# A change to a kernel

A Trainium2 kernel in raw Bass. Each change is traced through the code before it is run; then its result is given, and at the end why.

## The inputs

From the reference program:

~~~python
kernel_name = 'mk_adj_resnorm_d2_adj_r2_8f942a'
_drawn_inputs = setup_inputs
def setup_inputs(seed: int=0):
    np.random.seed(seed)
    _w = jnp.asarray
    def _rec_inputs():
        import jax
        import jax.numpy as jnp
        _gk = jax.random.key(seed)
        x = -0.000929 + 1 * jax.random.normal(jax.random.fold_in(_gk, 1), (8192, 128), jnp.float32)
        _a = jax.random.bernoulli(jax.random.fold_in(_gk, 2), 0.000244141, (8192, 8192))
        _a = jnp.logical_or(_a, jnp.swapaxes(_a, -1, -2))
        _a = jnp.logical_or(_a, jnp.eye(8192, dtype=bool))
        _af = _a.astype(jnp.float32)
        adj = _af
        return (x, adj)
    x, adj = _rec_inputs()
    def _L0_gnn_setup():
        import jax, jax.numpy as jnp
        import numpy as np
        N = 4096
        F_IN = 128
        H = 2
        DH = 64
        NEG = -1000000000.0
        key = jax.random.key(seed)
        k1, k2, k3, k4, k5 = jax.random.split(key, 5)
        node_features = jax.random.normal(k1, (N, F_IN), dtype=jnp.float32)
        adj = (jax.random.uniform(k2, (N, N)) < 32.0 / N).astype(jnp.float32)
        adj = jnp.maximum(adj, jnp.eye(N, dtype=jnp.float32))
        W = jax.random.normal(k3, (H, F_IN, DH), dtype=jnp.float32) * 0.1
        a_self = jax.random.normal(k4, (H, DH), dtype=jnp.float32) * 0.1
        a_neigh = jax.random.normal(k5, (H, DH), dtype=jnp.float32) * 0.1
        bias = jnp.zeros((H * DH,), dtype=jnp.float32)
        return {'node_features': node_features, 'adj_matrix': adj, 'W': W, 'a_self': a_self, 'a_neigh': a_neigh, 'bias': bias}
    _L0_gnn_all = _L0_gnn_setup()
    _L0_gnn_in = {k: v for k, v in _L0_gnn_all.items() if k in ('W', 'a_self', 'a_neigh', 'bias')}
    del _L0_gnn_all
    def _L1_gnn_setup():
        import jax, jax.numpy as jnp
        import numpy as np
        N, D = (4096, 128)
        EDGE_PROB = 0.005
        COS_EPS = 1e-08
        key = jax.random.key(seed)
        kx, ka = jax.random.split(key)
        x = jax.random.normal(kx, (N, D), dtype=jnp.float32)
        adj = (jax.random.uniform(ka, (N, N)) < EDGE_PROB).astype(jnp.float32)
        return {'t': jnp.float32(0.0), 'x': x, 'adj': adj, 'alpha': jnp.float32(0.5), 'beta': jnp.float32(1.0)}
    _L1_gnn_all = _L1_gnn_setup()
    _L1_gnn_in = {k: v for k, v in _L1_gnn_all.items() if k in ('t', 'alpha', 'beta')}
    del _L1_gnn_all
    return {'x': x, 'adj': adj, 'L0_gnn_W': _L0_gnn_in['W'], 'L0_gnn_a_self': _L0_gnn_in['a_self'], 'L0_gnn_a_neigh': _L0_gnn_in['a_neigh'], 'L0_gnn_bias': _L0_gnn_in['bias'], 'L1_gnn_t': _L1_gnn_in['t'], 'L1_gnn_alpha': _L1_gnn_in['alpha'], 'L1_gnn_beta': _L1_gnn_in['beta']}
def setup_inputs(seed=0):
    import zlib
    import numpy as np
    out = dict(_drawn_inputs(seed))
    spreads = {'L0_gnn_bias': (0.0, 0.1)}
    factors = {}
    for name, (base, spread) in spreads.items():
        noise = np.random.default_rng([zlib.crc32(name.encode()), seed]).standard_normal(out[name].shape)
        drawn = base * np.exp(spread * noise) if base else spread * noise
        out[name] = jnp.asarray(drawn.astype(out[name].dtype))
    for name, factor in factors.items():
        out[name] = (out[name] * factor).astype(out[name].dtype)
    return out
~~~

## The kernel

This version passes the check below. Parts that the changes do not touch are left out, as marked.

~~~python
from contextlib import ExitStack
import concourse.bass as bass
from concourse import mybir
from concourse.alu_op_type import AluOpType as ALU
ACT = mybir.ActivationFunctionType
F32 = mybir.dt.float32
F16 = mybir.dt.float16
I32 = mybir.dt.int32
U32 = mybir.dt.uint32
BF16 = mybir.dt.bfloat16
AX_X = mybir.AxisListType.X
RMAX = bass.bass_isa.ReduceOp.max
P = 128
# ... lines 14 to 16 left out
def graph_layers_kernel(nc, x, adj, W, a_self, a_neigh, bias, t_in, alpha, beta, out):
    N, D = x.shape
    H, _, DH = W.shape
    NT = N // P
    GB = 4
    GW = GB * P
    NG = N // GW
    CJ = 4
    RING = 4
    CYC = CJ * RING
    TURNS = NT // CYC
    WC = D + H
    VC = 3 * WC + 1
    XC = 2 * D + 2
    DC = 2 * D
    AC = DC + D + 1
# ... lines 33 to 36 left out
    QT = 4
    NQ = NT // QT
# ... lines 39 to 42 left out
    SLOTS = 16
    ROW = D + 2
    OWN_ABS, OWN_IS, OWN_LIST = ROW, ROW + 1, ROW + 2 + SLOTS
    OWN = OWN_LIST + SLOTS
    LISTED = OWN - ROW
    THIRDS = 3
    SIZES = (4, 8, SLOTS)
    PARTS = 16
    NDQ = 4
# ... lines 52 to 59 left out
    scratch_own = nc.dram_tensor("scratch_own", (N, OWN), F32, kind="Internal").ap()
# ... lines 61 to 63 left out
    with ExitStack() as ctx:
        def sb(name, shape, dt):
            return ctx.enter_context(nc.sbuf_tensor(name, shape, dt))
        def sem(name):
            return ctx.enter_context(nc.semaphore(name))
        psum = ctx.enter_context(nc.psum_tensor("psum", [P, 8, 512], F32))
        ring = sb("ring", [P, RING, CJ, GW], F32)
        ring_bf = ring[:].bitcast(BF16).rearrange("p r t (w e) -> p r t w e", e=2)
        nodes = sb("nodes", [P, NT, ROW], F32)
# ... lines 73 to 80 left out
        rows = [piece.rearrange("p (b s c) -> p b s c", b=QT, s=SLOTS) for piece in
# ... lines 82 to 92 left out
        order_i = carve(NT, I32)
        node_ix = carve(NT, I32)
# ... lines 95 to 101 left out
        G = wide[:].rearrange("p (t c) -> p t c", c=WC)
# ... lines 103 to 113 left out
        ones32 = wide[:, rest:rest + P]
        own = [ring[:].rearrange("p r t w -> p (r t w)")[:, i * QT * OWN:(i + 1) * QT * OWN].rearrange(
# ... lines 116 to 120 left out
        xT = edge
        ta = sb("ta", [P, GB, D], F32)
        tb = sb("tb", [P, GB, D], F32)
# ... lines 124 to 128 left out
        own_ix, store_ix = (u_flat[:, i * THIRDS * QT:(i + 1) * THIRDS * QT].bitcast(U32).rearrange(
            "p (h c) -> p h c", h=THIRDS) for i in range(2))
        quotient = u_flat[:, 2 * THIRDS * QT:3 * THIRDS * QT].rearrange("p (h c) -> p h c", h=THIRDS)
        ident = sb("ident", [P, P], F32)
        Wx = sb("Wx", [P, WC], F32)
        zeros = sb("zeros", [P, VC + 1], BF16)
        ones16 = sb("ones16", [P, P], F16)
        bias_bc = sb("bias_bc", [P, D], F32)
        total_bc = sb("total_bc", [P, D], F32)
        a_bc = bias_bc
        deg = sb("deg", [P, NT], F32)
        norm2 = sb("norm2", [P, NT], F32)
# ... lines 141 to 161 stand in the diff
        mhalf = sb("mhalf", [P, GB], F32)
        x_in = [sem(f"x_in{k}") for k in range(4)]
# ... lines 164 to 167 left out
        chunk_in = [sem(f"chunk_in{s}") for s in range(RING)]
# ... lines 169 to 172 left out
        xT_ps = sem("xT_ps")
        xT_sb = sem("xT_sb")
# ... lines 175 to 180 stand in the diff
        eh_ready = sem("eh_ready")
        part_hi = sem("part_hi")
        rest1 = sem("rest1")
        part_mid = sem("part_mid")
        table_ready = sem("table_ready")
        scal_ready = sem("scal_ready")
        scal_exp = sem("scal_exp")
        sums_ready = sem("sums_ready")
# ... lines 189 to 208 left out
        unit_ps = sem("unit_ps")
        unit_hi_ready = sem("unit_hi_ready")
        unit_ready = sem("unit_ready")
        dx_f32 = sem("dx_f32")
        dx_hi_ready = sem("dx_hi_ready")
        dx_ready = sem("dx_ready")
# ... lines 215 to 218 left out
        edge_ready = sem("edge_ready")
        hi_ready = sem("hi_ready")
        lo_ready = sem("lo_ready")
        split_free = sem("split_free")
        acc_ready = sem("acc_ready")
        diff_summed = sem("diff_summed")
        u_free = sem("u_free")
        att_copied = sem("att_copied")
        out_ready = sem("out_ready")
        stored = sem("stored")
        row_free = sem("row_free")
        dis_ready = sem("dis_ready")
        dve_chain = sem("dve_chain")
        dve_chain1 = sem("dve_chain1")
        wait_carrier = sem("wait_carrier")
        pool_wait_carrier = sem("pool_wait_carrier")
# ... lines 235 to 243 stand in the diff
        coef_ready = sem("coef_ready")
        diag_ready = sem("diag_ready")
# ... lines 246 to 251 left out
        g_out = sem("g_out")
        g_stored = [sem(f"g_stored{i}") for i in range(THIRDS)]
# ... lines 254 to 260 stand in the diff
                else:
                    with engine.If(taken > sizes[0]):
                        choose(sizes[1:])
                    with engine.Else():
# ... lines 265 to 269 left out
        def _(sp):
            sp.dma_start(Wx[:, 0:D].rearrange("p (h d) -> p h d", h=H),
                         W.rearrange("h f d -> f h d")).then_inc(w_in, 16)
            sp.dma_start(a_bc[:], a_neigh.rearrange("h d -> (h d)").partition_broadcast(P)).then_inc(a_in, 16)
            sp.dma_start(alpha_t, alpha.rearrange("a b -> (a b)").partition_broadcast(P)).then_inc(ab_in, 16)
            sp.dma_start(beta_t, beta.rearrange("a b -> (a b)").partition_broadcast(P)).then_inc(ab_in, 16)
            for k in range(4):
                sp.dma_start(nodes[:, k * (NT // 4):(k + 1) * (NT // 4), 0:D], x_quarters[k]).then_inc(x_in[k], 16)
            sp.wait_ge(wx_ready, 1)
            sp.dma_start(bias_bc[:], bias.partition_broadcast(P)).then_inc(bias_in, 16)
            def load_chunks(layer):
                with sp.Fori(0, NG) as g:
                    with sp.Fori(0, TURNS) as turn:
                        for s in range(RING):
                            sp.wait_ge(chunk_free, layer * NG * TURNS * RING + (g * TURNS + turn) * RING + s + 1)
# ... lines 285 to 292 stand in the diff
                    for third in range(THIRDS):
                        sp.wait_ge(g_stored[third], (q3 + 1) * QT * 16)
                        sp.sem_inc(g_out_free, 1)
                sp.wait_ge(g_stored[0], (NQ // THIRDS + 1) * QT * 16)
                sp.sem_inc(g_out_free, 1)
            sp.nop()
        @block.gpsimd
        def _(pool):
# ... lines 301 to 303 left out
            pool.memset(ident[:], 0.0).then_inc(consts, 1)
            pool.wait_ge(consts, 4)
            pool.affine_select(out=ident[:], in_=ident[:], compare_op=ALU.not_equal, fill=1.0, base=0,
                               pattern=[[-1, P]], channel_multiplier=1).then_inc(consts, 1)
            pool.memset(bits[:], 0.0).then_inc(consts, 1)
            for r in range(BITS):
                pool.wait_ge(consts, 6 + r)
# ... lines 311 to 318 stand in the diff
                pool.tensor_tensor(rstd, var, mhalf[:, 0:GB], ALU.pow).then_inc(rstd_ready, 1)
# ... lines 320 to 332 stand in the diff
                        pool.wait_ge(unit_ps, q2 * 2 + 1)
                        pool.tensor_tensor(unit_f[b], nodes[:, tiles, 0:D],
                                           rnorm[:, tiles].unsqueeze(2).broadcast_to([P, QT, D]),
                                           ALU.mult).then_inc(unit_f32, 1)
                with pool.Fori(0, NG) as g:
# ... lines 338 to 340 left out
                    pool.dma_start(out_groups[g], tb[:]).then_inc(stored, 16)
                    pool.wait_ge(stored, g * 16 + 16)
# ... lines 343 to 373 stand in the diff
                def store(q, third):
                    pool.wait_ge(g_out, q + 1)
                    pool.sem_inc(pool_wait_carrier, 1)
                    for b in range(QT):
# ... lines 378 to 418 stand in the diff
                act.activation(V[:, tiles, WC:2 * WC], G[:, tiles, :], ACT.Copy).then_inc(part_mid, 1)
            with act.Fori(0, NG) as g:
                tiles = bass.ds(g * GB, GB)
                act.wait_ge(sums_ready, g + 1)
                act.wait_ge(words_used, g + 1)
                for b in range(GB):
                    act.activation(words[:, b, 0:NW], psum[:, GB + b, 0:NW], ACT.Copy).then_inc(words_free, 1)
                act.wait_ge(elu_in, g + 1)
                act.activation(tb[:], tb[:], ACT.Exp).then_inc(elu_exp, 1)
                act.wait_ge(rows_ready, g + 1)
                act.dma_start(scratch_groups[g], nodes[:, tiles, :]).then_inc(rows_stored, 16)
                act.dma_start(own_groups[g][:, :, 0:ROW], nodes[:, tiles, :]).then_inc(rows_stored, 16)
# ... lines 431 to 437 stand in the diff
                               scale=beta_scale).then_inc(score_exp, 1)
            with act.If(dense > 0):
                with act.Fori(0, NQ) as q:
                    tiles = bass.ds(q * QT, QT)
                    act.activation(xsplit[:, tiles, 0:D], nodes[:, tiles, 0:D], ACT.Copy,
                                   scale=SPLIT).then_inc(x1_hi, 1)
                with act.Fori(0, NQ // 2) as q2:
                    for b in range(2):
# ... lines 446 to 449 left out
                        act.wait_ge(unit_ps, q + 2)
# ... lines 451 to 453 left out
                with act.Fori(0, NG) as g:
                    with act.Fori(0, TURNS) as turn:
                        base = act.snap((g * TURNS + turn) * CYC)
                        for k in range(CYC):
                            exp_scores((k + 1) % SB, base + k + 1)
                            act.wait_ge(edge_ready, base + k + 2)
                            act.wait_ge(split_free, base + k + 1)
                            act.activation(edge_hi[:, k % NH, :], edge[:, k % NE, :], ACT.Copy).then_inc(hi_ready, 1)
                    act.wait_ge(diff_summed, g + 2)
                    act.wait_ge(u_free, g + 1)
                    act.activation(u[:, :, 0:D + 1], acc[:, :, DC:AC], ACT.Copy).then_inc(att_copied, 1)
            with act.Else():
                def near_weights(q, third, size):
# ... lines 467 to 470 left out
                    for d in range(PARTS):
                        act.wait_ge(diag_used, q * PARTS + d + 1)
                        for k in range(QT * size // PARTS):
                            b, s = divmod(d * (QT * size // PARTS) + k, size)
                            last = act.activation(diag[d % NDQ][:, k, :], ident[:], ACT.Copy,
                                                  scale=coef[third][:, b, 1 + s:2 + s])
                        last.then_inc(diag_ready, 1)
# ... lines 478 to 483 left out
        def _(pe):
            pe.sem_inc(chunk_free, RING)
            pe.sem_inc(sums_free, GB)
            pe.sem_inc(words_free, GB)
            pe.sem_inc(diag_used, NDQ)
            pe.sem_inc(near_read, THIRDS)
# ... lines 490 to 507 stand in the diff
                    pe.wait_ge(xT_sb, q2 * 2 + b + 1)
# ... lines 509 to 523 stand in the diff
                            pe.wait_ge(sums_free, g * GB + b + 1)
                            pe.wait_ge(words_free, g * GB + b + 1)
# ... lines 526 to 544 stand in the diff
                sweep(0, D, True)
                with pe.Fori(0, NQ) as q:
                    for t in range(QT):
                        for part in (0, D + 1):
                            nc.tensor.matmul(psum[:, 0, 0:D], ones16[:], xsplit[:, q * QT + t, part:part + D],
                                             start=False, stop=False, skip_group_check=True)
                sweep(0, D, False).then_inc(total_ps, 1)
                with pe.Fori(0, NQ // 2) as q2:
                    pe.wait_ge(unit_ready, q2 * 2 + 1)
                    for b in range(2):
                        pe.wait_ge(unit_f32, q2 * 2 + b + 1)
                        for t in range(QT):
                            last = nc.tensor.transpose(psum[:, GB + b, t * P:(t + 1) * P], unit_f[b][:, t, :], ident[:])
                        last.then_inc(unit_ps, 1)
                pe.wait_ge(unit_ready, NQ + 1)
                pe.wait_ge(dx_ready, NQ + 1)
                pe.wait_ge(total_read, 1)
                def scores(bank, tile, group):
# ... lines 563 to 566 left out
                    nc.tensor.matmul(psum[:, GB + bank, :], lo_j, hi_i, start=False, stop=True).then_inc(score_ps, 1)
                for n in range(AHEAD):
                    scores(n, n, 0)
                with pe.Fori(0, NG) as g:
# ... lines 571 to 574 left out
                    with pe.Fori(0, TURNS) as turn:
# ... lines 576 to 578 left out
                        for s in range(RING):
                            pe.wait_ge(chunk_in[s], (g * TURNS + turn + NG * TURNS + 1) * 16)
                            for t in range(CJ):
                                k = s * CJ + t
                                pe.wait_ge(edge_ready, base + k + 1)
# ... lines 584 to 591 left out
                                pe.wait_ge(lo_ready, base + k + 2)
                                for b in range(GB):
                                    w_hi = edge_hi[:, k % NH, b * P:(b + 1) * P]
                                    w_lo = edge_lo[:, k % NH, b * P:(b + 1) * P]
                                    first = nc.tensor.matmul(psum[:, b, DC:AC], w_hi, xsplit[:, j, 0:D + 1],
                                                             start=False, stop=False, skip_group_check=True)
                                    if t == CJ - 1 and b == 0:
                                        first.then_inc(chunk_free, 1)
                                    nc.tensor.matmul(psum[:, b, DC:DC + D], w_hi, xsplit[:, j, D + 1:2 * D + 1],
                                                     start=False, stop=False, skip_group_check=True)
                                    last = nc.tensor.matmul(psum[:, b, DC:AC], w_lo, xsplit[:, j, 0:D + 1],
                                                            start=False, stop=False, skip_group_check=True)
                                last.then_inc(split_free, 1)
                    for b in range(GB):
# ... lines 606 to 612 stand in the diff
                        nc.tensor.matmul(psum[:, 7, 0:D], ones32, nodes[:, q * QT + t, 0:D],
                                         start=False, stop=False, skip_group_check=True)
                sweep(7, D, False).then_inc(total32_ps, 1)
                pe.wait_ge(total32_read, 1)
                def near_sums(q, third, size):
                    pe.wait_ge(near_read, q + 1)
                    for d in range(PARTS):
                        pe.wait_ge(diag_ready, q * PARTS + d + 1)
                        for k in range(QT * size // PARTS):
                            b, s = divmod(d * (QT * size // PARTS) + k, size)
                            last = nc.tensor.matmul(psum[:, third, b * D:(b + 1) * D], diag[d % NDQ][:, k, :],
                                                    rows[third][:, b, s, 0:D], start=s == 0, stop=s == size - 1)
                        last.then_inc(diag_used, 1)
# ... lines 626 to 631 left out
        def _(dve):
# ... lines 633 to 644 left out
            def settled():
                dve.sem_inc(wait_carrier, 1)
            link = Chain(dve_chain)
            def per_tile(ap):
                return ap.unsqueeze(2).broadcast_to([P, GB, D])
# ... lines 650 to 655 stand in the diff
            dve.wait_ge(a_in, 16)
            link(v.tensor_tensor(ta[:, 0, :], Wx[:, 0:D], a_bc[:], ALU.mult))
            v.tensor_reduce(Wx[:, D:WC], ta[:, 0, :].rearrange("p (h d) -> p h d", h=H), AX_X,
                            ALU.add).then_inc(wx_ready, 1)
            dve.wait_ge(ab_in, 32)
            link(v.tensor_scalar(neg_beta, beta_t, -1.0, None, ALU.mult))
            v.tensor_scalar(beta_scale, beta_t, 1.0 / (SPLIT * SPLIT), None, ALU.mult)
            v.tensor_tensor(neg_abs, beta_t, neg_beta, ALU.min).then_inc(scal_ready, 1)
# ... lines 664 to 692 stand in the diff
            v.tensor_scalar(sig_s, sig, 1.0 / SPLIT, None, ALU.mult)
            v.tensor_scalar(neg_sig, sig, -1.0, None, ALU.mult)
            link(v.tensor_scalar(n_c0, c0, float(N), None, ALU.mult))
            FIRST = link.n
            def centre(y, link, done):
# ... lines 698 to 702 left out
                v.tensor_scalar(var, ss, 1.0 / D, LN_EPS, ALU.mult, ALU.add).then_inc(done, 1)
            def quotient_and_norm(g, tiles):
                dve.wait_ge(sums_ready, g + 1)
                v.tensor_scalar(counts_deg(tiles), psum[:, 0:GB, 3 * WC], 1.0, None, ALU.mult)
                for b in range(GB):
                    v.tensor_reduce(u[:, b, :], psum[:, b, 0:3 * WC].rearrange("p (k c) -> p c k", k=3), AX_X,
                                    ALU.add).then_inc(sums_free, 1)
# ... lines 710 to 716 left out
                v.tensor_scalar(tb[:], ta[:], 0.0, None, ALU.min).then_inc(elu_in, 1)
# ... lines 718 to 776 left out
            def dense_layer():
# ... lines 778 to 808 left out
                with dve.Fori(0, NG) as g:
                    with dve.Fori(0, TURNS) as turn:
# ... lines 811 to 821 left out
                        for k in range(CYC):
# ... lines 823 to 825 left out
                            v.tensor_tensor(edge_lo[:, k % NH, :], edge[:, k % NE, :], edge_hi[:, k % NH, :],
                                            ALU.subtract).then_inc(lo_ready, 1)
# ... lines 828 to 830 left out
                    v.tensor_reduce(ta[:], acc[:, :, 0:DC].rearrange("p b (k c) -> p b c k", k=2), AX_X,
                                    ALU.add).then_inc(diff_summed, 1)
                    dve.wait_ge(att_copied, g + 2)
# ... lines 834 to 837 left out
                    dve.wait_ge(row_free, g + 1)
                    v.tensor_tensor(tb[:], u[:, :, 0:D], all_tiles(total_bc[:]), ALU.add).then_inc(u_free, 1)
                    dve.wait_ge(u_free, g + 2)
                    link1(v.tensor_tensor(tb[:], tb[:], per_tile(nn), ALU.mult))
                    dve.wait_ge(diff_summed, g + 2)
                    link1(v.tensor_tensor(ta[:], ta[:], per_tile(mean), ALU.mult))
                    link1(v.tensor_tensor(ta[:], ta[:], tb[:], ALU.add))
                    link1(v.scalar_tensor_tensor(out=tc[:], in0=nodes[:, tiles, 0:D], scalar=neg_sig, in1=ta[:],
                                                op0=ALU.mult, op1=ALU.add))
                    centre(tc[:], link1, var_ready)
                    dve.wait_ge(rstd_ready, g + NG + 1)
                    v.tensor_tensor(tb[:], ta[:], per_tile(rstd), ALU.mult).then_inc(out_ready, 1)
# ... lines 850 to 857 stand in the diff
                    for b in range(QT):
                        near(v.tensor_tensor(prod[b % 2][:, 0:size, :], near_rows[:, b, 0:size, 0:D],
                                             mine[:, b, 0:D].unsqueeze(1).broadcast_to([P, size, D]), ALU.mult))
                        ins = v.tensor_reduce(cosine[:, b, 1:size + 1], prod[b % 2][:, 0:size, :], AX_X, ALU.add)
# ... lines 862 to 869 left out
                    taken = mine[:, :, OWN_IS:OWN_IS + size + 1]
# ... lines 871 to 888 left out
                def weigh(q, third, base):
                    reach = dve.value_load(due_i[0:1, bass.ds(q, 1)], min_val=16 * QT,
                                           max_val=16 * QT * SLOTS * (NQ // THIRDS + 1))
                    def quad(size):
                        dve.wait_ge(gathered[third], reach)
                        coefficients(q, third, base, size)
                    by_size(dve, q, quad)
                def finish(q, third, base):
# ... lines 897 to 903 left out
                    v.tensor_tensor(tc[:], ta[:], sums, ALU.add).then_inc(near_read, 1)
                    dve.wait_ge(near_read, q + THIRDS + 1)
                    centre(tc[:], near, g_var)
                    dve.wait_ge(g_out_free, q + 1)
                    v.tensor_copy(store_ix[:, third, :], node_ix[:, bass.ds(q * QT, QT)].bitcast(U32))
# ... lines 909 to 917 stand in the diff
                LINKS_AB = LINKS_A + LINKS_B
                weigh(0, 0, 0)
                with dve.Fori(0, NQ // THIRDS) as q3:
                    for third in range(THIRDS):
                        q = q3 * THIRDS + third
                        base = dve.snap(q * LINKS_AB + LINKS_A)
                        next_own((q + THIRDS) % NQ, third)
                        weigh(q + 1, (third + 1) % THIRDS, base)
# ... lines 926 to 931 stand in the diff
                tiles = bass.ds(g * GB, GB)
                link.start(dve.snap(g * LINKS0 + FIRST))
# ... lines 934 to 938 left out
                                ALU.min).then_inc(rows_ready, 1)
                dve.wait_ge(rows_ready, g + 1)
# ... lines 941 to 949 stand in the diff
                link(v.max(out=order[:, k:k + 8], in_=counts[:]))
                if k + 8 < NT:
                    link(v.match_replace(out=counts[:], in_to_replace=order[:, k:k + 8], in_values=counts[:],
                                         imm_value=0.0))
# ... lines 954 to 977 stand in the diff
                gathered_layer()
            dve.nop()
# ... lines 980 to 998 left out
~~~

## The check

Each version is built for the chip and then run in the instruction-level simulator with its race detector on. The run must end, and the outputs must be finite and agree with the reference within bounds. A version can fail by a data race, a semaphore race, a deadlock, NaN or inf, wrong values, a read of memory that it has not written, or a refusal by the build. The simulator fills memory that was never written with NaN and refuses most reads of bytes that still belong to an earlier tile.

## Change 1, to the kernel above

~~~diff
--- before.py
+++ after.py
@@ -141,21 +141,22 @@
         node_id = sb("node_id", [P, NT], F32)
         bits = sb("bits", [P, WPT], BF16)
         counts = sb("counts", [P, NT], F32)
-        longest = sb("longest", [P, NQ + 1], F32)
-        most = sb("most", [P, NQ + 1], F32)
-        steps = sb("steps", [P, NQ + 1], I32)
+        longest = sb("longest", [P, NT + 1], F32)
+        most = psum[:, 7, 0:NT + 1]
+        steps = sb("steps", [P, NT + 1], I32)
         due = sb("due", [P, NT], F32)
         due_i = sb("due_i", [P, NT], I32)
         degree = sb("degree", [P, NT], F32)
         node_q = sb("node_q", [P, GB], F32)
         sm = sb("sm", [P, 40], F32)
-        shorts = sm[:, 38:39]
+        peak = sm[:, 38:39]
         smax, negmax = sm[:, 0:H], sm[:, 2:2 + H]
         alpha_t, beta_t = sm[:, 4:5], sm[:, 5:6]
         neg_beta, neg_abs, c0 = sm[:, 6:7], sm[:, 7:8], sm[:, 8:9]
         beta_scale, sig, neg_sig, n_c0, sig_s = sm[:, 9:10], sm[:, 10:11], sm[:, 11:12], sm[:, 12:13], sm[:, 13:14]
         mean, ss, var, rstd, nn = (sm[:, 16 + 4 * i:20 + 4 * i] for i in range(5))
-        gmax = sm[:, 36:36 + H]
+        ones_k = ta[:, 1, :]
+        peaks = tb[:, 0, :]
         dx_f = (ta, tb)
         unit_f = (tc[:], u[:, :, 0:D])
         rden = sb("rden", [P, GB, H], F32)
@@ -175,6 +176,9 @@
         h_ps = sem("h_ps")
         h_sb = sem("h_sb")
         smax_ready = sem("smax_ready")
+        smax_turned = sem("smax_turned")
+        peaks_ready = sem("peaks_ready")
+        counts_turned = sem("counts_turned")
         gmax_ready = sem("gmax_ready")
         negmax_ready = sem("negmax_ready")
         e_ready = sem("e_ready")
@@ -235,9 +239,9 @@
         counted = sem("counted")
         counts_max = sem("counts_max")
         chosen = sem("chosen")
-        gather_start = sem("gather_start")
         gathered = [sem(f"gathered{i}") for i in range(THIRDS)]
-        own_in = [sem(f"own_in{b}") for b in range(QT)]
+        own_in = [[sem(f"own_in{i}_{b}") for b in range(QT)] for i in range(THIRDS)]
+        rows_clear = sem("rows_clear")
         own_ix_ready = sem("own_ix_ready")
         cos_ready = sem("cos_ready")
         cos_exp = sem("cos_exp")
@@ -254,7 +258,7 @@
         g_out_free = sem("g_out_free")
         acc = psum[:, 0:GB, :]
         def by_size(engine, q, quad):
-            taken = engine.value_load(steps[0:1, bass.ds(q, 1)], min_val=1, max_val=SLOTS)
+            taken = engine.value_load(steps[0:1, bass.ds(q * QT, 1)], min_val=1, max_val=SLOTS)
             def choose(sizes):
                 if len(sizes) == 1:
                     quad(sizes[0])
@@ -285,8 +289,10 @@
                             sp.dma_start(ring[:, s], adj_chunks[g, turn * RING + s]).then_inc(chunk_in[s], 16)
             load_chunks(0)
             sp.wait_ge(chosen, 1)
-            dense = sp.value_load(steps[0:1, NQ:NQ + 1], min_val=0, max_val=1)
+            dense = sp.value_load(steps[0:1, NT:NT + 1], min_val=0, max_val=1)
             with sp.If(dense > 0):
+                for b in range(THIRDS * QT):
+                    sp.wait_ge(own_in[b // QT][b % QT], 16)
                 load_chunks(1)
             with sp.Else():
                 with sp.Fori(0, NQ // THIRDS) as q3:
@@ -311,8 +317,6 @@
                 pool.affine_select(out=bits[:], in_=bits[:], compare_op=ALU.not_equal, fill=float(2 ** r), base=-r,
                                    pattern=[[-BITS, WPT]], channel_multiplier=1).then_inc(consts, 1)
             pool.iota(due_i[:], pattern=[[P, NT]], base=1, channel_multiplier=1).then_inc(ids_ready, 1)
-            pool.wait_ge(smax_ready, 1)
-            pool.partition_all_reduce(gmax, smax, P, RMAX).then_inc(gmax_ready, 1)
             with pool.Fori(0, NG) as g:
                 tiles = bass.ds(g * GB, GB)
                 pool.wait_ge(var_ready, g + 1)
@@ -320,13 +324,25 @@
                 pool.tensor_tensor(dis[:, tiles], deg[:, tiles], mhalf[:, 0:GB], ALU.pow).then_inc(dis_ready, 1)
                 pool.wait_ge(norm_in, g + 1)
                 pool.tensor_tensor(rnorm[:, tiles], norm2[:, tiles], mhalf[:, 0:GB], ALU.pow).then_inc(norm_pow, 1)
-            pool.wait_ge(counted, 1)
-            pool.partition_all_reduce(most[:], longest[:], P, RMAX).then_inc(counts_max, 1)
+            for third in range(2):
+                pool.memset(rows[third][:, :, 1:, :], 0.0).then_inc(rows_clear, 1)
+            pool.wait_ge(rows_clear, 2)
+            def gather_own(q, third):
+                pool.wait_ge(own_ix_ready, q + 1)
+                pool.sem_inc(pool_wait_carrier, 1)
+                for b in range(QT):
+                    pool.indirect_dma_start(
+                        own[third][:, b, :], None, scratch_own,
+                        bass.IndirectOffsetOnAxis(ap=own_ix[:, third, b:b + 1], axis=0)).then_inc(own_in[third][b], 16)
             pool.wait_ge(rows_stored, 2 * 16 * NG)
             pool.wait_ge(lists_stored, 16 * NG + 1)
+            for q in range(THIRDS):
+                gather_own(q, q)
             pool.wait_ge(chosen, 1)
-            dense = pool.value_load(steps[0:1, NQ:NQ + 1], min_val=0, max_val=1)
+            dense = pool.value_load(steps[0:1, NT:NT + 1], min_val=0, max_val=1)
             with pool.If(dense > 0):
+                for b in range(THIRDS * QT):
+                    pool.wait_ge(own_in[b // QT][b % QT], 16)
                 with pool.Fori(0, NQ // 2) as q2:
                     for b in range(2):
                         tiles = bass.ds((q2 * 2 + b) * QT, QT)
@@ -343,31 +359,21 @@
                     pool.sem_inc(row_free, 1)
                 pool.wait_ge(stored, 16 * NG)
             with pool.Else():
-                def gather(q, third):
-                    pool.wait_ge(own_ix_ready, q + 1)
-                    pool.sem_inc(pool_wait_carrier, 1)
+                def gather(q, third, turn):
                     for b in range(QT):
-                        pool.indirect_dma_start(
-                            own[third][:, b, :], None, scratch_own,
-                            bass.IndirectOffsetOnAxis(ap=own_ix[:, third, b:b + 1], axis=0),
-                            ).then_inc(own_in[b], 16)
-                    def take(s):
-                        for b in range(QT):
-                            if s == 0:
-                                pool.wait_ge(own_in[b], (q + 1) * 16)
-                                pool.sem_inc(pool_wait_carrier, 1)
+                        def take_from(s):
                             pool.indirect_dma_start(
                                 rows[third][:, b, s, :], None, scratch,
                                 bass.IndirectOffsetOnAxis(ap=own[third][:, b, OWN_LIST + s:OWN_LIST + s + 1].bitcast(U32),
-                                                          axis=0),
-                                ).then_inc(gathered[third], 16)
-                    def take_from(s, taken):
-                        take(s)
-                        if s + 1 < SLOTS:
-                            with pool.If(taken > s + 1):
-                                take_from(s + 1, taken)
-                    take_from(0, pool.value_load(steps[0:1, bass.ds(q, 1)], min_val=1, max_val=SLOTS))
-                    pool.nop()
+                                                          axis=0)).then_inc(gathered[third], 16)
+                            if s + 1 < SLOTS:
+                                with pool.If(taken > s + 1):
+                                    take_from(s + 1)
+                        taken = pool.value_load(steps[0:1, bass.ds(q * QT + b, 1)], min_val=1, max_val=SLOTS)
+                        pool.wait_ge(own_in[third][b], (turn + 1) * 16)
+                        pool.sem_inc(pool_wait_carrier, 1)
+                        take_from(0)
+                        pool.nop()
                 def near_pow(q):
                     pool.wait_ge(g_var, q + 1)
                     pool.tensor_tensor(rstd, var, mhalf[:, 0:GB], ALU.pow).then_inc(g_rstd, 1)
@@ -378,41 +384,42 @@
                         pool.indirect_dma_start(
                             out, bass.IndirectOffsetOnAxis(ap=store_ix[:, third, b:b + 1], axis=0),
                             result[third][:, b, :], None).then_inc(g_stored[third], 16)
-                def pool_step(q, third):
+                def pool_step(q, third, turn):
                     near_pow(q)
-                    gather(q + THIRDS, third)
+                    gather_own(q + THIRDS, third)
+                    gather(q + THIRDS, third, turn)
                     store(q, third)
-                pool.wait_ge(gather_start, 1)
-                gather(0, 0)
-                gather(1, 1)
+                gather(0, 0, 0)
+                gather(1, 1, 0)
                 pool.wait_ge(total32_ps, 1)
-                gather(2, 2)
+                gather(2, 2, 0)
                 STEADY = (NQ - THIRDS) // THIRDS
                 with pool.Fori(0, STEADY) as q3:
                     for third in range(THIRDS):
-                        pool_step(q3 * THIRDS + third, third)
+                        pool_step(q3 * THIRDS + third, third, q3 + 1)
                 for q in range(STEADY * THIRDS, NQ):
                     if q + THIRDS < NQ:
-                        pool_step(q, q % THIRDS)
+                        pool_step(q, q % THIRDS, q // THIRDS + 1)
                     else:
                         near_pow(q)
                         store(q, q % THIRDS)
             pool.nop()
         @block.scalar
         def _(act):
-            with act.Fori(0, NQ // 2) as q2:
-                act.wait_ge(h_ps, q2 * 2 + 1)
-                for b in range(2):
-                    act.wait_ge(xT_ps, q2 * 2 + b + 1)
-                    act.activation(xT[:, b, :], psum[:, b, :], ACT.Copy).then_inc(xT_sb, 1)
+            with act.Fori(0, NQ // 4) as q4:
+                for k in range(2):
+                    act.wait_ge(h_ps, q4 * 4 + k * 2 + 1)
+                    for b in range(2):
+                        act.wait_ge(xT_ps, q4 * 4 + k * 2 + b + 1)
+                        act.activation(xT[:, k * 2 + b, :], psum[:, k * 6 + b, :], ACT.Copy).then_inc(xT_sb, 1)
             act.wait_ge(scal_ready, 1)
             act.activation(c0, neg_abs, ACT.Exp).then_inc(scal_exp, 1)
             act.activation(sig, alpha_t, ACT.Exp, scale=-1.0).then_inc(scal_exp, 1)
             act.wait_ge(negmax_ready, 1)
             for h in range(H):
                 act.activation(G[:, :, D + h], G[:, :, D + h], ACT.Exp, bias=negmax[:, h:h + 1]).then_inc(e_ready, 1)
-            for k in range(TURNS):
-                tiles = slice(k * CYC, (k + 1) * CYC)
+            for k in range(NT // CJ):
+                tiles = slice(k * CJ, (k + 1) * CJ)
                 act.wait_ge(eh_ready, k + 1)
                 act.activation(V[:, tiles, 0:WC], G[:, tiles, :], ACT.Copy).then_inc(part_hi, 1)
                 act.wait_ge(rest1, k + 1)
@@ -431,7 +438,7 @@
                 act.wait_ge(lists_ready, g + 1)
                 act.dma_start(own_groups[g][:, :, ROW:OWN], lists).then_inc(lists_stored, 16)
             act.wait_ge(chosen, 1)
-            dense = act.value_load(steps[0:1, NQ:NQ + 1], min_val=0, max_val=1)
+            dense = act.value_load(steps[0:1, NT:NT + 1], min_val=0, max_val=1)
             def exp_scores(bank, n):
                 act.wait_ge(score_ps, n + 1)
                 act.activation(psum[:, GB + bank, :], psum[:, GB + bank, :], ACT.Exp, bias=neg_abs,
@@ -490,18 +497,23 @@
             pe.sem_inc(g_out_free, THIRDS)
             pe.sem_inc(lists_stored, 1)
             pe.sem_inc(split_free, NH)
-            for start in (h_ps, unit_ps, unit_ready, dx_ready, diff_summed, att_copied, edge_ready, lo_ready, row_free,
+            pe.sem_inc(h_ps, 3)
+            for start in (unit_ps, unit_ready, dx_ready, diff_summed, att_copied, edge_ready, lo_ready, row_free,
                           words_used):
                 pe.sem_inc(start, 1)
             pe.wait_ge(consts, 6 + BITS)
             pe.wait_ge(wx_ready, 1)
-            for q2 in range(NQ // 2):
+            def turn_x(q2):
                 pe.wait_ge(x_in[q2 // 2], 16)
                 for b in range(2):
                     for t in range(QT):
-                        last = nc.tensor.transpose(psum[:, b, t * P:(t + 1) * P], nodes[:, (q2 * 2 + b) * QT + t, 0:D],
-                                                   ident[:])
+                        last = nc.tensor.transpose(psum[:, q2 % 2 * 6 + b, t * P:(t + 1) * P],
+                                                   nodes[:, (q2 * 2 + b) * QT + t, 0:D], ident[:])
                     last.then_inc(xT_ps, 1)
+            turn_x(0)
+            for q2 in range(NQ // 2):
+                if q2 + 1 < NQ // 2:
+                    turn_x(q2 + 1)
                 if q2:
                     pe.wait_ge(h_sb, q2 * 2)
                 for b in range(2):
@@ -509,15 +521,21 @@
                     for t in range(QT):
                         c = (t % 2) * 256
                         last = nc.tensor.matmul(psum[:, 2 + 2 * b + t // 2, c:c + WC],
-                                                xT[:, b, t * P:(t + 1) * P], Wx[:], start=True, stop=True)
+                                                xT[:, q2 % 2 * 2 + b, t * P:(t + 1) * P], Wx[:], start=True, stop=True)
                     last.then_inc(h_ps, 1)
             pe.wait_ge(h_sb, NQ)
+            def turn_and_spread(columns, n, turned, spread, done):
+                nc.tensor.transpose(psum[0:n, 6, 0:P], columns, ident[:]).then_inc(turned, 1)
+                pe.wait_ge(peaks_ready, spread)
+                nc.tensor.matmul(psum[:, 7, 0:n], ones_k[0:n, :], peaks[0:n, 0:n], start=True, stop=True).then_inc(done, 1)
+            pe.wait_ge(smax_ready, 1)
+            turn_and_spread(smax, H, smax_turned, 1, gmax_ready)
             def sweep(bank, cols, first):
                 return nc.tensor.matmul(psum[:, bank, 0:cols], zeros[:, 0:P], zeros[:, 0:cols],
                                         start=first, stop=not first, skip_group_check=True)
-            def neighbour_sums(g, turn, first):
-                pe.wait_ge(table_ready, turn + 1)
+            def neighbour_sums(g, turn, first, end):
                 for s in range(RING):
+                    pe.wait_ge(table_ready, turn * RING + s + 1)
                     pe.wait_ge(chunk_in[s], (g * TURNS + turn + 1) * 16)
                     for b in range(GB):
                         if first and s == 0:
@@ -526,19 +544,21 @@
                         for t in range(CJ):
                             adj_ji = ring_bf[:, s, t, b * P:(b + 1) * P, 1]
                             nc.tensor.matmul(psum[:, b, 0:VC], adj_ji, V[:, turn * CYC + s * CJ + t, 0:VC],
-                                             start=first and s == 0 and t == 0, stop=False, skip_group_check=True)
+                                             start=first and s == 0 and t == 0,
+                                             stop=end and s == RING - 1 and t == CJ - 1, skip_group_check=True)
                             last = nc.tensor.matmul(psum[:, GB + b, bass.ds((turn * CYC + s * CJ + t) * WPT, WPT)],
                                                     adj_ji, bits[:], start=True, stop=True, skip_group_check=True)
                     last.then_inc(chunk_free, 1)
             with pe.Fori(0, NG) as g:
-                neighbour_sums(g, 0, True)
-                with pe.Fori(1, TURNS) as turn:
-                    neighbour_sums(g, turn, False)
-                for b in range(GB):
-                    last = sweep(b, VC, False)
-                last.then_inc(sums_ready, 1)
+                neighbour_sums(g, 0, True, False)
+                with pe.Fori(1, TURNS - 1) as turn:
+                    neighbour_sums(g, turn, False, False)
+                neighbour_sums(g, TURNS - 1, False, True)
+                sweep(0, 1, False).then_inc(sums_ready, 1)
+            pe.wait_ge(counted, 1)
+            turn_and_spread(longest[:], NT + 1, counts_turned, 2, counts_max)
             pe.wait_ge(chosen, 1)
-            dense = pe.value_load(steps[0:1, NQ:NQ + 1], min_val=0, max_val=1)
+            dense = pe.value_load(steps[0:1, NT:NT + 1], min_val=0, max_val=1)
             with pe.If(dense > 0):
                 pe.wait_ge(x1_lo, NG)
                 pe.wait_ge(sums_free, NG * GB + GB)
@@ -606,7 +626,6 @@
                         last = sweep(b, AC, False)
                     last.then_inc(acc_ready, 1)
             with pe.Else():
-                pe.wait_ge(gather_start, 1)
                 sweep(7, D, True)
                 with pe.Fori(0, NQ) as q:
                     for t in range(QT):
@@ -650,6 +669,7 @@
             def all_tiles(ap):
                 return ap.unsqueeze(1).broadcast_to([P, GB, D])
             v.memset(V[:, :, 3 * WC], 1.0)
+            link(v.memset(ones_k, 1.0))
             dve.wait_ge(ids_ready, 1)
             v.tensor_copy(node_id[:], due_i[:])
             dve.wait_ge(w_in, 16)
@@ -664,29 +684,36 @@
             with dve.Fori(0, NQ // 2) as q2:
                 for b in range(2):
                     q = q2 * 2 + b
-                    dve.wait_ge(h_ps, q + 2)
+                    dve.wait_ge(h_ps, q + 4)
                     h_quad = psum[:, 2 + 2 * b:4 + 2 * b, :].rearrange("p k (t c) -> p (k t) c", c=256)
                     v.tensor_copy(G[:, bass.ds(q * QT, QT), :], h_quad[:, :, 0:WC]).then_inc(h_sb, 1)
             dve.wait_ge(h_sb, NQ)
             v.tensor_reduce(smax, G[:, :, D:WC].rearrange("p t h -> p h t"), AX_X, ALU.max).then_inc(smax_ready, 1)
+            def over_partitions(n, turned):
+                dve.wait_ge(turned, 1)
+                link(v.tensor_reduce(peak[0:n], psum[0:n, 6, 0:P], AX_X, ALU.max))
+                v.tensor_scalar(peaks[0:n, 0:n], ident[0:n, 0:n], peak[0:n], None, ALU.mult).then_inc(peaks_ready, 1)
+            over_partitions(H, smax_turned)
             dve.wait_ge(gmax_ready, 1)
-            v.tensor_scalar(negmax, gmax, -1.0, None, ALU.mult).then_inc(negmax_ready, 1)
+            v.tensor_scalar(negmax, psum[:, 7, 0:H], -1.0, None, ALU.mult).then_inc(negmax_ready, 1)
             dve.wait_ge(e_ready, H)
             def times_e(k):
-                tiles = slice(k * CYC, (k + 1) * CYC)
+                tiles = slice(k * CJ, (k + 1) * CJ)
                 h_view = G[:, tiles, 0:D].rearrange("p t (h d) -> p t h d", h=H)
-                v.tensor_tensor(h_view, h_view, G[:, tiles, D:WC].unsqueeze(3).broadcast_to([P, CYC, H, DH]),
+                v.tensor_tensor(h_view, h_view, G[:, tiles, D:WC].unsqueeze(3).broadcast_to([P, CJ, H, DH]),
                                 ALU.mult).then_inc(eh_ready, 1)
             times_e(0)
-            for k in range(TURNS):
-                tiles = slice(k * CYC, (k + 1) * CYC)
-                if k + 1 < TURNS:
+            for k in range(NT // CJ):
+                tiles = slice(k * CJ, (k + 1) * CJ)
+                if k + 1 < NT // CJ:
                     times_e(k + 1)
                 dve.wait_ge(part_hi, k + 1)
                 v.tensor_tensor(G[:, tiles, :], G[:, tiles, :], V[:, tiles, 0:WC], ALU.subtract).then_inc(rest1, 1)
                 dve.wait_ge(part_mid, k + 1)
                 v.tensor_tensor(V[:, tiles, 2 * WC:3 * WC], G[:, tiles, :], V[:, tiles, WC:2 * WC],
                                 ALU.subtract).then_inc(table_ready, 1)
+            dve.wait_ge(table_ready, NT // CJ)
+            link(v.memset(ones32, 1.0))
             dve.wait_ge(scal_exp, 2)
             link(v.tensor_scalar(sig, sig, 1.0, None, ALU.add))
             link(v.reciprocal(sig, sig))
@@ -850,8 +877,6 @@
                     assert link1.n == LINKS1, link1.n
             def gathered_layer():
                 near = Chain(dve_chain1)
-                def next_own(q, third):
-                    v.tensor_copy(own_ix[:, third, :], node_ix[:, bass.ds(q * QT, QT)].bitcast(U32)).then_inc(own_ix_ready, 1)
                 def coefficients(q, third, base, size):
                     near.start(base)
                     near_rows, mine, all_slots = rows[third], own[third], slice(0, size + 1)
@@ -909,9 +934,6 @@
                     dve.wait_ge(g_rstd, q + 1)
                     v.tensor_tensor(result[third], ta[:], per_tile(rstd), ALU.mult).then_inc(g_out, 1)
                     assert near.n == LINKS_B, near.n
-                v.memset(ones32, 1.0).then_inc(gather_start, 1)
-                for q in range(THIRDS):
-                    next_own(q, q)
                 dve.wait_ge(total32_ps, 1)
                 v.tensor_scalar(total_bc[:], psum[:, 7, 0:D], c0, None, ALU.mult).then_inc(total32_read, 1)
                 dve.wait_ge(total32_read, 1)
@@ -926,6 +948,8 @@
                         finish(q, third, base + LINKS_A)
                 dve.wait_ge(g_out, NQ - 1)
                 finish(NQ - 1, 0, (NQ - 1) * LINKS_AB + LINKS_A)
+            def next_own(q, third):
+                v.tensor_copy(own_ix[:, third, :], node_ix[:, bass.ds(q * QT, QT)].bitcast(U32)).then_inc(own_ix_ready, 1)
             dve.wait_ge(bias_in, 16)
             v.memset(lists[:, :, 1], 1.0)
             with dve.Fori(0, NG) as g:
@@ -941,9 +965,10 @@
                 list_neighbours(g, tiles)
                 assert link.n == LINKS0, link.n
             link.start(NG * LINKS0 + FIRST)
+            link(v.memset(ones_k, 1.0))
             link(v.scalar_tensor_tensor(out=due[:], in0=counts[:], scalar=1.0, in1=degree[:], op0=ALU.add,
                                         op1=ALU.not_equal))
-            v.tensor_reduce(longest[:, NQ:NQ + 1], due[:], AX_X, ALU.max)
+            v.tensor_reduce(longest[:, NT:NT + 1], due[:], AX_X, ALU.max)
             link(v.scalar_tensor_tensor(out=counts[:], in0=counts[:], scalar=float(N), in1=node_id[:], op0=ALU.mult,
                                         op1=ALU.add))
             for k in range(0, NT, 8):
@@ -954,24 +979,22 @@
             link(v.tensor_scalar(order_i, order, -1.0, None, ALU.add))
             v.tensor_scalar(node_ix, order_i, N - 1, None, ALU.bitwise_and)
             link(v.tensor_scalar(order_i, order_i, N.bit_length() - 1, None, ALU.logical_shift_right))
-            v.tensor_copy(longest[:, 0:NQ], order_i.rearrange("p (q t) -> p q t", t=QT)[:, :, 0]).then_inc(counted, 1)
+            v.tensor_copy(longest[:, 0:NT], order_i).then_inc(counted, 1)
+            for q in range(THIRDS):
+                next_own(q, q)
+            over_partitions(NT + 1, counts_turned)
             dve.wait_ge(counts_max, 1)
-            link(v.tensor_scalar(due[:, 0:NQ], most[:, 0:NQ], 1.0, None, ALU.max))
-            first = due[:, 0:THIRDS]
-            link(v.memset(first, float(SIZES[0])))
-            for small, large in zip(SIZES, SIZES[1:]):
-                link(v.tensor_scalar(longest[:, 0:THIRDS], most[:, 0:THIRDS], float(small), float(large - small),
-                                     ALU.is_gt, ALU.mult))
-                link(v.tensor_tensor(first, first, longest[:, 0:THIRDS], ALU.add))
-            v.tensor_copy(steps[:, 0:NQ], due[:, 0:NQ])
-            v.memset(steps[:, NQ:NQ + 1], 1)
-            link(v.tensor_scalar(due[:, 0:NQ], due[:, 0:NQ], 16.0 * QT, None, ALU.mult))
+            link(v.tensor_scalar(due[:], most[:, 0:NT], 1.0, None, ALU.max))
+            v.tensor_copy(steps[:, 0:NT], due[:])
+            v.tensor_copy(steps[:, NT:NT + 1], most[:, NT:NT + 1])
+            link(v.tensor_reduce(counts[:, 0:NQ], due[:].rearrange("p (q t) -> p q t", t=QT), AX_X, ALU.add))
+            link(v.tensor_scalar(counts[:, 0:NQ], counts[:, 0:NQ], 16.0, None, ALU.mult))
             for q in range(THIRDS, NQ, THIRDS):
                 end = min(q + THIRDS, NQ)
-                link(v.tensor_tensor(due[:, q:end], due[:, q:end], due[:, q - THIRDS:end - THIRDS], ALU.add))
-            v.tensor_copy(due_i[:], due[:]).then_inc(chosen, 1)
+                link(v.tensor_tensor(counts[:, q:end], counts[:, q:end], counts[:, q - THIRDS:end - THIRDS], ALU.add))
+            v.tensor_copy(due_i[:, 0:NQ], counts[:, 0:NQ]).then_inc(chosen, 1)
             dve.wait_ge(chosen, 1)
-            dense = dve.value_load(steps[0:1, NQ:NQ + 1], min_val=0, max_val=1)
+            dense = dve.value_load(steps[0:1, NT:NT + 1], min_val=0, max_val=1)
             with dve.If(dense > 0):
                 dense_layer()
             with dve.Else():
~~~

### Trace

**Step 1, the hunks in order.**
- `longest`, `steps` grow to NT+1 = 65 columns; `most` becomes `psum[:, 7, 0:65]`; `peak` is sm column 38; `ones_k` is `ta[:, 1, :]`; `peaks` is `tb[:, 0, :]`.
- New semaphores: `smax_turned`, `peaks_ready`, `counts_turned`, `rows_clear`; `own_in` becomes 3 x 4; `gather_start` goes.
- `by_size` reads `steps[q*QT]`; SP reads `dense` at column NT and waits on `own_in` in the dense branch.
- Pool drops both partition reduces, clears `rows[0]`, `rows[1]`, issues three own gathers before `chosen`, and gathers per tile.
- ACT copies x through banks 0, 1 and 6, 7 into four `xT` slots; the table split runs in 16 pieces.
- PE pipelines the transposes, adds `turn_and_spread`, and drops most closing sweeps.
- DVE adds `over_partitions`, moves the `ones32` memset, and recomputes steps and due values. The dense flag is no longer memset to 1.

**Step 2, the x pipeline.** NT = 64, NQ = 16, NG = 16, TURNS = 4. `h_ps` starts at 3. ACT for q2 waits `h_ps >= 2*q2 + 1`: 1, 3, then 5 for q2 = 2, which needs both h matmul quads of q2 = 0. Those read slots 0 and 1, which q2 = 2 rewrites. At q2 = 7 the wait is 15, and 3 + 12 increments supply it. DVE waits q + 4, so quad q is finished. PE writes `turn_x(q2+1)` over the banks of q2-1 only after having waited for `xT_sb` of q2-1. Banks 2 to 5 stay under `h_sb`. No deadlock appears: `turn_x(1)` needs only x and free banks 6, 7. The slot index reaches 3 in `xT = edge`, whose size NE stands in left-out lines; NE must serve `k % NE` over turns of 16, and no conflict is shown.

**Step 3, the maximum over partitions.** The transpose gives `psum[0:2, 6, 0:128]` from `smax`. DVE reduces it into `peak[0:2]`, linked, then scales `ident[0:n, 0:n]`. The matmul of `ones_k[0:n, :]` (K = n, M = 128) with the diagonal gives every partition the n maxima in bank 7. Who wrote `ones_k`? `link(v.memset(ones_k, 1.0))` before; `ta[:, 0, :]` used for Wx is another row. `ident` reaches DVE through PE's wait on `consts`. Operands are fp32, outputs stay inside one bank, and each DVE operation has one tensor input. `negmax` reads bank 7 before PE's word matmuls can write it, because those need `table_ready`, which follows `negmax` on DVE.

**Step 4, the second use.** `ones_k` is set again after the NG loop, since `ta` was overwritten. `longest` is whole: column NT by the reduce, columns 0 to 63 by the copy carrying `counted`. PE waits `counted`, transposes to `psum[0:65, 6, 0:128]`, then waits `peaks_ready >= 2`, the second increment. DVE's counts depend on all word copies, so banks 6 and 7 have no open ACT reader. `most` is read twice before `chosen`, and PE's `sweep(7, D, True)` or dense transposes come after `chosen`. The bank reuse is ordered.

**Step 5, table pieces and sums.** `table_ready` reaches 16. PE waits `turn*4 + s + 1`: 1 first, 16 last; piece k covers tiles 4k to 4k+3, the same as `turn*CYC + s*CJ + t`. The turns are 0, 1 to 2, then 3. Is the sum complete when `sums_ready` rises with only a bank 0 sweep? The Trainium skill's TensorE page states that matmuls complete in program order, so banks 1 to 3 are complete as well. The sweep adds zero to one column.

**Step 6, `ones32`.** The memset follows `table_ready >= 16`, when ACT and DVE have finished with G, and is linked. PE reads it after `chosen`. Whether another view of `wide` overlaps it lies in left-out lines.

**Step 7, which branch runs.** The flag is now the maximum of `counts + 1 != degree`. Off-diagonal degrees average about 4, so 16 slots should very probably hold all lists and the gathered branch runs, where the old memset of 1 forced dense. Its arithmetic must therefore be followed.

**Step 8, steps and due.** Counts are sorted descending per partition, so column maxima also descend and `steps[q*QT]` bounds the quad. Gather increments are 16 per tile and slot. The due value is 16 times the sum of four steps, accumulated over q-3; q = 15 adds to q = 12. DVE waits on `gathered[third]` with that same total. The smallest value, 64, equals `min_val`; the largest, 6144, equals `max_val`.

**Step 9, unwritten slots.** Size 4 may read slots that a tile with fewer steps never gathered. `rows[0]` and `rows[1]` are cleared from slot 1, and slot 0 is always gathered. Is `rows[2]` left at NaN? A piece takes 4*16*130 = 8320 words, exactly `nodes`, and `gather(2, 2, 0)` waits `total32_ps`, the last reader of nodes, which points to that alias. Nodes are finite. The piece list itself is left out. Unlisted slots are taken out by `taken`.

**Step 10, are the clears ordered?** Pool clears after `norm_in` of g = 15, which follows the last `sums_ready`, so V is free by then. Gathers wait `rows_clear >= 2`. DVE may still be building lists for g = 15; if words or lists shared the pieces, this would race, but no printed line shows that. In the dense branch nothing printed orders ACT's `xsplit` write after the clear either, though that branch is not expected to run.

**Step 11, own gathers.** Each needs `own_ix_ready` q + 1. `next_own(0..2)` comes before DVE waits on PE or Pool, so nothing circles. `own` lies in the ring, whose chunks are finished when all `rows_stored` are in. Waits: q = 0 at 16, loop trip q3 at `(q3+2)*16`, q = 15 at 96, the sixth gather of third 0. `own_ix[third]` is rewritten only after `weigh` of its previous user, which waits for gathers issued after `own_in`. `own[third]` is rewritten after `g_var`, past its readers.

**Step 12, chain counts and removed waits.** FIRST is taken after the added links, and the loop body keeps LINKS0. Both `gather_start` waits go with the memset they guarded, now covered by `chosen`. Pool's value loads grow from one per quad to four; the Trainium skill does not say how many registers hold them.

**Step 13, weighing.** No printed line gives a fault. The riskiest access is the early clear of `rows[0]` and `rows[1]`; against its readers it is closed by `pool.wait_ge(rows_clear, 2)`, and against V by the last `sums_ready`. What remains is an unseen alias of those pieces, NE, and Pool's registers. The forecast is a pass.

Verdict before the run: it passes the check (chance of passing: 75 in 100).

### Result

The version passed the check.

## Why change 1 passed

A near version failed with a data race:

~~~text
RaceCondition: Single-core race (core 0)
READ(due) without proper synchronization with prior op WRITE(due) which is DVE instruction #1397, but this READ is only synchronized with DVE instructions through #1396.
Prior Instruction I-9533 : DVE TensorScalarPtr wait:S[dve_chain]>=R[DVE_tmp_9530] out=[dt.float32@due_set:[[64, 128], [1, 64]]] in=[dt.float32@counts_set:[[64, 128], [1, 64]], 1, dt.float32@degree_set:[[64, 128], [1, 64]]] op0=AluOpType.add reverse0=False op1=AluOpType.not_equal reverse1=False apply_transpose=False is_tensor_scalar_addr=False is_scalar_tensor_tensor=True is_tensor_tensor_scan=False negate_second_output=False  update:S[dve_chain]++1
[cut]
~~~

From that version to this one:

~~~diff
--- before.py
+++ after.py
@@ -965,6 +965,6 @@
                 list_neighbours(g, tiles)
                 assert link.n == LINKS0, link.n
+            link.start(NG * LINKS0 + FIRST)
             link(v.memset(ones_k, 1.0))
-            link.start(NG * LINKS0 + FIRST)
             link(v.scalar_tensor_tensor(out=due[:], in0=counts[:], scalar=1.0, in1=degree[:], op0=ALU.add,
                                         op1=ALU.not_equal))
~~~

The easiest place to break is the vector engine's chain after the `NG` loop. `link(...)` raises `dve_chain` by one and counts itself in `link.n`; `link.start(NG * LINKS0 + FIRST)` sets the number from which later waits are reckoned. The change adds `link(v.memset(ones_k, 1.0))` there. In this version the memset follows `link.start`, so its increment is included in every later target.

The near version has the two lines swapped. The memset still raises `dve_chain`, but `link.start` then sets a base that leaves it out, so each later wait in that chain is one too low. The message shows it: the write of `due` is instruction #1397, and the read is synchronized only through #1396. The write is the `TensorScalarPtr` with `add` and `not_equal`. The message names no reader; it is likely `v.tensor_reduce(longest[:, NT:NT + 1], due[:], AX_X, ALU.max)`.

The rule comes from the code and the message: an increment must be counted on the same side of the reset as it is issued. The Vector page supports the need for a wait, since it says that DRAIN does not make a same-engine read-after-write safe.

On a chip. No chip run of this version is shown, and a pass in the simulator leaves that open.

The trace in hindsight. The forecast was right. Step 12 came nearest the deciding place, checking `FIRST` and `LINKS0`, but never set the new memset against `link.start`; step 4 noted that memset only for its data.

Step 11 is false in "comes before DVE waits on PE or Pool": the code waits earlier, for example `dve.wait_ge(gmax_ready, 1)`. The three calls precede the waits on `counts_turned` and `counts_max` and those of the layer that follows.

Steps 2, 6, 9 and 10 rested on left-out lines (`NE`, the aliases of `wide`, the pieces behind `rows`), and step 12 left Pool's registers open. The pass settles the build and the branch taken in the simulator; the dense branch is likely not run.

To carry over. When a linked instruction is added near a reset of a chain's base, check whether its increment falls before or after the reset, and recount the next wait against the write that it must cover.
